# A change to a kernel

A Trainium2 kernel in raw Bass. Each change is traced through the code before it is run; then its result is given, and at the end why.

## The inputs

From the reference program:

~~~python
kernel_name = 'mk_prb_d2_jaxref_r8_d898b8'
~~~

The reference program's inputs, by name, type and shape:

~~~text
L0_attn_x: float32 [4, 512, 256]
L0_attn_w_q: float32 [256, 256]
L0_attn_w_k: float32 [256, 64]
L0_attn_w_v: float32 [256, 64]
L0_attn_w_o: float32 [256, 256]
L0_attn_attn_norm_w: float32 [256]
L0_attn_moe_norm_w: float32 [256]
L0_attn_gate_w: float32 [256, 8]
L0_attn_w1: float32 [8, 256, 128]
L0_attn_w3: float32 [8, 256, 128]
L0_attn_w2: float32 [8, 128, 256]
L0_ffn_W1: float32 [7, 256, 256]
L0_ffn_Wg: float32 [7, 256, 256]
L0_ffn_W2: float32 [7, 256, 256]
L0_ffn_Ws1: float32 [256, 256]
L0_ffn_Wsg: float32 [256, 256]
L0_ffn_Ws2: float32 [256, 256]
L0_ffn_gate_w: float32 [256, 7]
L0_ffn_gate_b: float32 [7]
L0_ffn_biases: float32 [7]
L1_attn_w_qkv: float32 [768, 256]
L1_attn_w_proj: float32 [256, 256]
L1_attn_b_proj: float32 [256]
L1_ffn_W_fc: float32 [1024, 256]
L1_ffn_W_proj: float32 [256, 1024]
~~~

## The kernel

This version passes the check below. Parts that the changes do not touch are left out, as marked.

~~~python
import concourse.bass as bass
from concourse import mybir
from contextlib import ExitStack
F32 = mybir.dt.float32
FR = mybir.dt.float32r
BF16 = mybir.dt.bfloat16
ALU = mybir.AluOpType
ACT = mybir.ActivationFunctionType
AX = mybir.AxisListType
P = 128
B, L, D = 4, 512, 256
NT = L // P
T = B * NT
DK = D // P
HQ, HKV, HD = 16, 4, 16
REP = HQ // HKV
QK = (HQ + HKV) * HD
QKV = QK + HKV * HD
EPS = 1e-5
BIG = -1e30
NE = 8
GW = 8 * (2 * B - 1)
HF, HM = 256, 128
H2, D2 = 8, 32
HID = 1024
HB = HID // P
GROUP = 64
NG = HID * D // P // GROUP
FEPS = 2.0 ** -23
TERN_EDGE = 257 / 512
PARTS = 6
ROWS = PARTS * HD
AUG = ROWS + HD
U0 = 4 * P
class Ring:
    def __init__(self, depth, uses):
        self.depth, self.total = depth, len(uses)
        self.index, self.by, self.count = {}, [], {"act": 0, "dve": 0}
        for r, (name, who) in enumerate(uses):
            self.index[name] = r
            self.count[who] += 1
            self.by.append((who, self.count[who]))
        assert self.total % depth == 0
    def written(self, b, name):
        return self.total * b + self.index[name] + 1
    def full(self, b, name):
        return self.total * (b + 1) + self.index[name] + 1
SHARE = (4, 2, 1, 1)
P1 = [(g, t, range(j, j + SHARE[t])) for g in range(HKV) for t in range(NT) for j in range(0, REP, SHARE[t])]
P2 = [(g, kb, range(j, j + SHARE[3 - kb])) for g in range(HKV) for kb in range(NT)
      for j in range(0, REP, SHARE[3 - kb])]
P2_LAST = [max(n for n, (g, kb, _) in enumerate(P2) if NT * g + kb == s) for s in range(HQ)]
QT_DVE, MT_DVE = (1, 3, 5), (1, 3, 5, 7)
AV_LAG = 2
RING1 = Ring(3, [(("qkv", t), "act") for t in range(NT)]
             + [(("kt", g), "dve") for g in range(HKV)]
             + [(("qt", i), "dve" if i in QT_DVE else "act") for i in range(HQ // 2)]
# ... lines 58 to 60 left out
             + [(("ot", t), "dve") for t in range(NT)]
             + [(("ao", k), "dve") for k in range(DK)]
             + [(("wo", t), "dve") for t in range(NT // 2)])
LAYER2 = ([("kv", t) for t in range(NT)] + [("h", 0), ("q", 0), ("q", 1), ("hi", 0), ("h", 1), ("lo", 0), ("vk", 0)]
          + [("h", 2), ("hi", 1), ("y", 0), ("lo", 1)] + [("o1", t) for t in range(NT)]
          + [("hi", 2), ("h", 3), ("lo", 2), ("y", 1), ("ot", 0), ("ot", 1)]
          + [("hi", 3), ("h", 4), ("lo", 3), ("y", 2), ("hi", 4), ("h", 5), ("lo", 4), ("y", 3)]
          + [("hi", 5), ("h", 6), ("lo", 5), ("y", 4), ("hi", 6), ("h", 7), ("lo", 6), ("y", 5)]
          + [("hi", 7), ("pr", 0), ("pr", 1), ("lo", 7), ("y", 6), ("pr", 2), ("pr", 3), ("y", 7), ("sum", 0), ("fin", 0)])
RING2 = Ring(5, [(s, "act" if s[0] in ("kv", "q") else "dve") for s in LAYER2
                 if s[0] in ("kv", "q", "vk", "h", "o1", "ot", "pr")])
KEEP = 3
SLOTS = 50
PLACES = dict(start=1, qkv=1, rope=4, split0=5, split1=2, qt=(2, 5, 7), p1=(1, 3, 5, 7, 9), p0=1, negm=2, mt=(2, 4), p2=(), av=1, ot=1,
              ao=2, wo=1)
def layer1_body():
    slot = [0]
    body = []
    def experts(n):
        for _ in range(n):
            if slot[0] < SLOTS:
                body.append(("x", slot[0]))
                slot[0] += 1
    experts(PLACES["start"])
    body += [("qkv", t) for t in range(NT)]
    experts(PLACES["qkv"])
    body.append(("rope", 0))
    experts(PLACES["rope"])
    body.append(("split", 0))
    experts(PLACES["split0"])
    body.append(("split", 1))
    body.append(("w", 1))
    experts(PLACES["split1"])
    for g in range(HKV):
        body.append(("kt", g))
    for i in range(HQ // 2):
        body.append(("qt", i))
        if i in PLACES["qt"]:
            experts(1)
    experts(PLACES["p0"])
    for n in range(len(P1)):
        body.append(("p1", n))
        if n % 11 in PLACES["p1"]:
            experts(1)
    body.append(("negm", 0))
    body.append(("w", 2))
    experts(PLACES["negm"])
    for i in range(HQ // 2):
        body.append(("mt", i))
        if i in PLACES["mt"]:
            experts(1)
    for n in range(len(P2)):
        body.append(("p2", n))
        if n in PLACES["p2"]:
            experts(1)
        if n in P2_LAST[AV_LAG:]:
            body.append(("av", P2_LAST.index(n) - AV_LAG))
    experts(PLACES["av"])
    body += [("av", s) for s in range(HQ - AV_LAG, HQ)]
    experts(PLACES["ot"])
    for t in range(NT):
        body.append(("ot", t))
    experts(PLACES["ao"])
    body += [("ao", k) for k in range(DK)]
    experts(PLACES["wo"])
    body += [("wo", t) for t in range(NT // 2)]
    experts(SLOTS)
    body += [("norm", 0)]
    return body
BODY1 = layer1_body()
U_STEPS = [i for i, (name, k) in enumerate(BODY1) if name == "x" and k < 48 and k % 3 == 1]
U_BEFORE = sum(i < BODY1.index(("av", 0)) for i in U_STEPS)
assert not any(BODY1.index(("av", 0)) < i < BODY1.index(("ot", 0)) for i in U_STEPS)
def build(nc, x, cs, mask, ident, tri, w_qkv, w_o, anw, mnw, gate_f, gate_m, gate_b, bias_f,
          w_ffn, w_moe, w_qkv2, b_proj2, w_tern, out):
    ctx, att, first, late, raws, exp, acts = (ExitStack() for _ in range(7))
    def mem(name, shape, dt=F32, where=ctx):
        return where.enter_context(nc.sbuf_tensor(name, shape, dt))
    def sem(name):
        return ctx.enter_context(nc.semaphore(name))
    with ctx:
# ... lines 142 to 165 left out
        wraw = mem("wraw", [P, 6 * HF], F32, exp)
        Wh = [mem(f"Wh{q}", [P, 6 * HF], FR, exp) for q in range(2)]
        Wl = [mem(f"Wl{q}", [P, 6 * HF], FR, exp) for q in range(2)]
# ... lines 169 to 181 left out
        qkv = mem("qkv", [P, NT, QK], F32, att)
        rq = mem("rq", [P, NT, QK], F32, att)
        rt = [mem(f"rt{i}", [P, NT, QK // 2], F32, att) for i in range(2)]
        ks = mem("ks", [P, NT, HKV, PARTS, HD], BF16, att)
# ... lines 186 to 195 left out
        qs = union[:, 0:NT * 7 * D // 2].bitcast(BF16).rearrange("p (t h s c) -> p t h s c", t=NT, h=HQ, s=7)
        q_rot = rq[:, :, 0:D].rearrange("p t (h c) -> p t h c", c=HD)
        k_rot = rq[:, :, D:QK].rearrange("p t (h c) -> p t h c", c=HD)
        PT = [v.rearrange("p (j q) -> p j q", j=REP) for v in
              (union[:, 0:4 * REP * P], union[:, 4 * REP * P:7 * REP * P],
               qkv[:, :, :].rearrange("p t c -> p (t c)")[:, 0:2 * REP * P], union[:, 7 * REP * P:8 * REP * P])]
        gcmp = [union[:, i * T * 64:(i + 1) * T * 64] for i in range(2)]
# ... lines 203 to 207 left out
        ao = mem("ao", [P, NT, D], F32, att)
# ... lines 209 to 239 left out
        o1 = mem("o1", [P, NT, D], F32, acts)
# ... lines 241 to 247 left out
        PS = [ctx.enter_context(nc.psum_tensor(f"PS{i}", [P, 512], F32)) for i in range(8)]
        OACC = PS[3]
        YB, SUMS = PS[5:7], PS[7]
# ... lines 251 to 254 left out
        tr_full, tr_hi, tr_done = map(sem, ["tr_full", "tr_hi", "tr_done"])
        lt_full, lt_out = sem("lt_full"), sem("lt_out")
        log_full, log_out, exp_ready = map(sem, ["log_full", "log_out", "exp_ready"])
        dve_front, dve_body1, pool_front, dve_body2, pool_set = map(
            sem, ["dve_front", "dve_body1", "pool_front", "dve_body2", "pool_set"])
        a_full = [sem("a_full1"), sem("a_full2")]
        a_free = [{w: sem(f"a_free_{w}{i}") for w in ("act", "dve")} for i in (1, 2)]
        rope_re, rope_im, split_h, split_r, split_m, split_l = map(
            sem, ["rope_re", "rope_im", "split_h", "split_r", "split_m", "split_l"])
        pad_zero, negm_ready, sel_done, av_done, o_out, ao_hi = map(
            sem, ["pad_zero", "negm_ready", "sel_done", "av_done", "o_out", "ao_hi"])
        ssq_ready, ve2_ready, r2_ready, hm_ready, x1_added = map(
            sem, ["ssq_ready", "ve2_ready", "r2_ready", "hm_ready", "x1_added"])
        XS = [{n: sem(f"expert_{n}_{i}") for n in ("raw_in", "split", "g_full", "u_full", "silu", "t_done",
                                            "hi_done", "lo_done", "o_full", "acc_done", "w_hi")} for i in ("f", "m")]
        tern_in, tern_abs, tern_sc, tern_sgn, tern_m, tern_ready, tt_full, tt_out = map(
            sem, ["tern_in", "tern_abs", "tern_sc", "tern_sgn", "tern_m", "tern_ready", "tt_full", "tt_out"])
        w2_split, xd_in, biased = map(sem, ["w2_split", "xd_in", "biased"])
        h2_added, sums_full = sem("h2_added"), sem("sums_full")
        ot_hi, relu_done, h_hi, h_sq, h_lo, vs_ready, rs_ready = map(
            sem, ["ot_hi", "relu_done", "h_hi", "h_sq", "h_lo", "vs_ready", "rs_ready"])
        w2_hi, pool_body1, pool_body3, dve_body3 = map(sem, ["w2_hi", "pool_body1", "pool_body3", "dve_body3"])
        for s in XS:
            s["scaled"] = sem("scaled_" + ("f", "m")[XS.index(s)])
        held = [sem("held_act"), sem("held_pool")]
        y_full, y_out, stored, yout_free, acts_set = map(sem, ["y_full", "y_out", "stored", "yout_free", "acts_set"])
        lgT = [c[0:8 * B, 0:L] for c in (gcmp[1], gcmq[1][:, :])]
        block = ctx.enter_context(nc.Block())
        def flat(t):
            return t[:, :, :].rearrange("p k c -> p (k c)")
        tb2, traw2 = (v[:, :, :, :].rearrange("p a g c -> p (a g) c") for v in (tb, traw))
        tabs2, tsc2, tth2 = (v[:, :, :].rearrange("p a g -> p (a g)") for v in (tabs, tscb, tth))
        def rope_views(i):
            def pairs(v):
                return v.rearrange("p t (h c two) -> p t h c two", c=HD // 2, two=2)
            src, dst = pairs(qkv[:, :, :]), pairs(rq[:, :, :])
            shape = [P, NT, HQ + HKV, HD // 2]
            cos, sin = (cs_s[:, c, :, :].rearrange("p t (o c) -> p t o c", o=1).to_broadcast(shape) for c in (0, 1))
            tmp = rt[i][:, :, :].rearrange("p t (h c) -> p t h c", c=HD // 2)
            return src[:, :, :, :, 0], src[:, :, :, :, 1], cos, sin, dst[:, :, :, :, i], tmp
        O_CREDIT = 4
        class Chain:
            def __init__(self, eng, semaphore, base=0):
                self.eng, self.sem, self.base, self.n = eng, semaphore, base, 0
            def __call__(self, instruction):
                instruction.then_inc(self.sem, 1)
                self.n += 1
                self.eng.wait_ge(self.sem, self.base + self.n)
        def hold(eng, counted):
            eng.sem_inc(counted, 1)
        def ring_done(ring, i, b, r):
            who, n = ring.by[r]
            return a_free[i][who], ring.count[who] * b + n + ring.count[who]
        def wait_full(eng, ring, i, b, name):
            eng.wait_ge(a_full[i], ring.full(b, name))
            return PS[ring.index[name] % ring.depth]
        def wait_done(eng, ring, i, b, name):
            eng.wait_ge(*ring_done(ring, i, b, ring.index[name]))
        def take_bank(eng, ring, i, b, name):
            r = ring.index[name]
            if r >= ring.depth:
                eng.wait_ge(*ring_done(ring, i, b, r - ring.depth))
            else:
                who, n = ring.by[ring.total - ring.depth + r]
                eng.wait_ge(a_free[i][who], ring.count[who] * b + n)
            return PS[r % ring.depth]
        def emptied(ins, ring, i, name):
            who, _ = ring.by[ring.index[name]]
            ins.then_inc(a_free[i][who], 1)
        def three(eng, psum, pairs, first=True, last=True):
            n = 0
            for (ah, al, bh, bl) in pairs:
                for lhs, rhs in ((ah, bh), (ah, bl), (al, bh)):
                    ins = eng.matmul(psum, lhs, rhs, start=first and n == 0, stop=last and n == 3 * len(pairs) - 1)
                    n += 1
            return ins
        BANKS = [dict(g=[PS[4]], u=[PS[5], OACC], o=[[PS[6], PS[7]]]),
                 dict(g=[PS[0], PS[1]], u=[PS[2], PS[3]], o=[[PS[4], PS[5]], [PS[6], PS[7]]])]
        BLOCKS = [HF // P, HM // P]
        HALVES = [8 * BLOCKS[0], 8 * BLOCKS[1]]
        def w_view(i, q, which):
            W = (Wh, Wl)[which][q]
            if i == 0:
                v = W[:, :].rearrange("p (m k c) -> p m k c", m=3, k=2)
                return v[:, 0], v[:, 1], v[:, 2]
            v = W[:, 0:4 * HM].rearrange("p (k m c) -> p m k c", m=2, k=2)
            return v[:, 0], v[:, 1], W[:, 4 * HM:4 * HM + D].rearrange("p (k c) -> p k c", k=1)
        def pe_up(eng, i, b, n, m, gate):
# ... lines 343 to 345 left out
            if gate and m == 0 and c == 0:
                eng.wait_ge(s["split"], 2 * b + q + 1)
            eng.wait_ge(s["silu" if gate else "t_done"], HALVES[i] * b + h + 1)
            bank = banks[h % len(banks)]
            j = 0 if gate else 1
# ... lines 351 to 353 left out
            ins = three(eng, bank[:, :], [(wh[:, k, cols], wl[:, k, cols], xTh[:, k, tok], xTl[:, k, tok])
                                          for k in range(DK)])
            ins.then_inc(s["g_full" if gate else "u_full"], 1)
        def pe_down(eng, i, b, n, part):
            s, q = XS[i], n // 4
# ... lines 359 to 370 left out
        def act_silu(eng, i, b, h):
            s = XS[i]
            eng.wait_ge(s["g_full"], HALVES[i] * b + h + 1)
            eng.wait_ge(s["lo_done"], HALVES[i] * b + h + 1)
            g = BANKS[i]["g"]
            eng.activation(hid_t[h % 2][:, :], g[h % len(g)][:, :], ACT.Silu).then_inc(s["silu"], 1)
        def act_hi(eng, i, b, h):
            s, n, m = XS[i], h // BLOCKS[i], h % BLOCKS[i]
            eng.wait_ge(s["t_done"], HALVES[i] * b + h + 1 + len(BANKS[i]["u"]))
            eng.wait_ge(s["o_full"], 16 * b + 2 * n - 2 + O_CREDIT)
            eng.activation(hid_h[n % 2][m][:, :], hid_t[h % 2][:, :], ACT.Copy).then_inc(s["hi_done"], 1)
        def dve_product(eng, i, b, h):
            s = XS[i]
            eng.wait_ge(s["u_full"], HALVES[i] * b + h + 1)
            eng.wait_ge(s["silu"], HALVES[i] * b + h + 1 + len(BANKS[i]["g"]))
            u = BANKS[i]["u"]
            eng.tensor_tensor(hid_t[h % 2][:, :], hid_t[h % 2][:, :], u[h % len(u)][:, :], ALU.mult)\
               .then_inc(s["t_done"], 1)
        def pool_lo(eng, i, b, h):
            s, n, m = XS[i], h // BLOCKS[i], h % BLOCKS[i]
            eng.wait_ge(s["hi_done"], HALVES[i] * b + h + 1)
            eng.tensor_tensor(hid_l[n % 2][m][:, :], hid_t[h % 2][:, :], hid_h[n % 2][m][:, :].bitcast(F32),
                              ALU.subtract).then_inc(s["lo_done"], 1)
        def dve_add(eng, i, b, n, part):
            s, q, c = XS[i], n // 4, n % 4
            eng.wait_ge(s["o_full"], 16 * b + 2 * n + part + 1 + O_CREDIT)
            eng.wait_ge(s["acc_done"], 16 * b + 2 * n + part + 1)
            bank = BANKS[i]["o"][n % len(BANKS[i]["o"])][part]
            for ti in range(2):
                t = NT * c + 2 * part + ti
                w = comb[i][:, t, 2 * b + q:2 * b + q + 1] if isinstance(b, int) else \
                    comb[i][:, t, bass.ds(2 * b + q, 1)]
                ins = eng.scalar_tensor_tensor(out=acc[:, t, :], in0=bank[:, ti * D:(ti + 1) * D], scalar=w,
                                               in1=acc[:, t, :], op0=ALU.mult, op1=ALU.add)
            ins.then_inc(s["acc_done"], 1)
        def expert_step(i, k, who, eng, b, last=False):
            n, s = divmod(k, 6 if i == 0 else 4)
            if i == 1:
                todo = {0: [("g", n + 2, 0), ("silu", n + 2)],
                        1: [("u", n + 2, 0), ("product", n + 2)],
                        2: [("down", n, 0)],
                        3: [("down", n, 1), ("hi", n + 2), ("lo", n + 2), ("add", n, 0), ("add", n, 1)]}[s]
                if last:
                    todo = [step for step in todo if step[1] < 8]
            elif n == 8:
                todo = {0: [("hi", 15), ("lo", 15), ("down", 7, 0)],
                        1: [("down", 7, 1), ("add", 7, 0), ("add", 7, 1)]}[s]
            else:
                todo = {0: [("g", n, 0), ("silu", 2 * n)],
                        1: [("u", n, 0), ("product", 2 * n)],
                        2: [("down", n - 1, 0), ("hi", 2 * n)],
                        3: [("g", n, 1), ("silu", 2 * n + 1), ("lo", 2 * n), ("add", n - 1, 0)],
                        4: [("u", n, 1), ("product", 2 * n + 1)],
                        5: [("down", n - 1, 1), ("hi", 2 * n + 1), ("add", n - 1, 1)]}[s]
                if s == 0 and n > 0:
                    todo = [("lo", 2 * n - 1)] + todo
                if s == 5 and n == 7:
                    todo.remove(("hi", 15))
            for what, a, *r in todo:
                if a < 0:
                    continue
                if who == "pe" and what in ("g", "u"):
                    pe_up(eng, i, b, a, r[0], what == "g")
                elif who == "pe" and what == "down":
                    pe_down(eng, i, b, a, r[0])
                elif who == "act" and what == "silu":
                    act_silu(eng, i, b, a)
                elif who == "act" and what == "hi":
                    act_hi(eng, i, b, a)
                elif who == "dve" and what == "product":
                    dve_product(eng, i, b, a)
                elif who == "pool" and what == "lo":
                    pool_lo(eng, i, b, a)
                elif who == "dve" and what == "add":
                    dve_add(eng, i, b, a, r[0])
        STATS = (22, 25, 28)
        MOE_FIRST, MOE_STEPS = range(-8, 0), 4 * 8
        def bodies(eng):
            with eng.Fori(0, B - 1) as b:
                yield b, False
            yield B - 1, True
# ... lines 452 to 464 left out
        def dve_normalise(eng, f, b):
            eng.wait_ge(rstd_ready, (0, None, B + 1)[f] + b + 1)
            for t in range(NT * b, NT * b + NT):
                ins = eng.tensor_scalar(xn[:, t, :], acc[:, t, :], mv[:, t, 0:1], rstd[:, t:t + 1],
                                        ALU.subtract, ALU.mult)
            ins.then_inc(norm_ready, 1)
        def front_bank(b, k):
            return PS[(DK * b + k) % 6]
# ... lines 473 to 494 left out
        def pe_logits(eng, f, b):
            eng.wait_ge(tr_done, 2 * B * f + DK * (b + 1))
            if b == 0:
                eng.wait_ge(gates_set, 1)
            n, place = 0, slice(8 * (B - 1 - b), 8 * (2 * B - 1 - b))
            for k in range(DK):
                tok = slice(b * L, (b + 1) * L)
                for g, xt in ((gh, xTh), (gl, xTh), (gh, xTl)):
                    ins = eng.matmul(PS[7][0:8 * B, :], g[f][:, k, place], xt[:, k, tok],
                                     start=b == 0 and n == 0, stop=b == B - 1 and n == 5)
                    n += 1
            ins.then_inc(lt_full, 1)
        def pe_logits_back(eng, f):
            eng.wait_ge(lt_out, f + 1)
            for t in range(NT):
                ins = eng.transpose(PS[6][:, t * 8 * B:(t + 1) * 8 * B], lgT[f][:, t * P:(t + 1) * P],
                                    idf[0:8 * B, 0:8 * B])
            ins.then_inc(log_full, 1)
        def act_front(eng, f):
            for b in range(B):
                for k in range(DK):
                    eng.wait_ge(tr_full, 2 * B * f + 2 * b + k + 1)
                    scale = mnw_s[:, k:k + 1] if f == 1 else 1.0
                    eng.activation(xTh[:, k, b * L:(b + 1) * L], front_bank(b, k)[:, :], ACT.Copy,
                                   scale=scale).then_inc(tr_hi, 1)
        def act_route(eng, f):
            eng.wait_ge(log_out, f + 1)
            eng.activation(gexp[:, :, 0:7 + f], glog[:, :, 0:7 + f], ACT.Exp).then_inc(exp_ready, 1)
        def act_logits(eng, f):
            eng.wait_ge(lt_full, B * (f + 1))
            eng.activation(lgT[f], PS[7][0:8 * B, :], ACT.Copy).then_inc(lt_out, 1)
        def dve_front_split(eng, f):
            for b in range(B):
                for k in range(DK):
                    eng.wait_ge(tr_hi, 2 * B * f + 2 * b + k + 1)
                    low, bank = xTl[:, k, b * L:(b + 1) * L], front_bank(b, k)[:, :]
                    high = xTh[:, k, b * L:(b + 1) * L].bitcast(F32)
                    if f == 1:
                        ins = eng.scalar_tensor_tensor(out=low, in0=bank, scalar=mnw_s[:, k:k + 1], in1=high,
                                                       op0=ALU.mult, op1=ALU.subtract)
                    else:
                        ins = eng.tensor_tensor(low, bank, high, ALU.subtract)
                    ins.then_inc(tr_done, 1)
        def dve_route(eng, f, link):
# ... lines 539 to 550 left out
            link(eng.tensor_reduce(small[:, :], glog[:, :, 0:E], AX.X, ALU.max))
            eng.tensor_tensor(glog[:, :, 0:E], glog[:, :, 0:E], row(small[:, :]), ALU.subtract).then_inc(log_out, 1)
            eng.wait_ge(exp_ready, f + 1)
            link(eng.tensor_reduce(small[:, :], gexp[:, :, 0:E], AX.X, ALU.add))
# ... lines 555 to 574 left out
            link(ins)
            if f == 0:
                eng.memset(comb[0][:, :, 7:8], 1.0)
        def split_weights(who, eng, i, b, j):
            s, W, n = XS[i], j % 2, (6 * HF, 4 * HM + D)[i]
            if who == "act":
                eng.wait_ge(s["raw_in"], 32 * b + 16 * j + 16)
                if j > 0:
                    eng.wait_ge(s["o_full"], 16 * b + 8 * (j - 1) + O_CREDIT)
                eng.activation(Wh[W][:, 0:n], wraw[:, 0:n], ACT.Copy).then_inc(s["w_hi"], 1)
            else:
                eng.wait_ge(s["w_hi"], 2 * b + j + 1)
                eng.tensor_tensor(Wl[W][:, 0:n], wraw[:, 0:n], Wh[W][:, 0:n].bitcast(F32), ALU.subtract)\
                   .then_inc(s["split"], 1)
        def load_expert(sp, i, b, j):
            s, n = XS[i], (6 * HF, 4 * HM + D)[i]
            if j > 0:
                sp.wait_ge(s["split"], 2 * b + j)
            src = (w_ffn, w_moe)[i]
            row = src[2 * b + j] if isinstance(b, int) else src[bass.ds(2 * b + j, 1)].rearrange("o p c -> p (o c)")
            sp.dma_start(wraw[:, 0:n], row).then_inc(s["raw_in"], 16)
        @block.sync
        def _(sp):
# ... lines 598 to 601 left out
            def load_columns(parts, b, loaded):
                for part, own in zip((xTh, xTl), parts):
                    cols = slice(b * L, (b + 1) * L) if isinstance(b, int) else bass.ds(b * L, L)
                    sp.dma_start(own[:, :, :].bitcast(F32), part[:, :, :].bitcast(F32)[:, :, cols])\
                        .then_inc(loaded, 16)
# ... lines 607 to 609 left out
            with sp.Fori(0, B - 1) as b:
                load_expert(sp, 0, b, 1)
                sp.wait_ge(a_full[0], RING1.full(b, ("qkv", NT - 1)))
                load_columns((xc_h, xc_l), b + 1, xc_in)
                load_expert(sp, 0, b, 2)
            load_expert(sp, 0, B - 1, 1)
            load_expert(sp, 0, B - 1, 2)
            sp.wait_ge(XS[0]["split"], NE + 1)
            load_expert(sp, 1, 0, 0)
            sp.wait_ge(hm_ready, B)
            sp.dma_start(wq2[:, :], w_qkv2).then_inc(l2_in, 16)
            sp.dma_start(traw[:, :, :, :].rearrange("p a g c -> p (a g c)"), w_tern).then_inc(l2_in, 16)
# ... lines 622 to 635 left out
        def _(act):
# ... lines 637 to 651 left out
            act.activation(idb[:, :], idf[:, :], ACT.Copy)
            act.activation(mask_s[:, :], mask_f[:, :], ACT.Copy).then_inc(const_set, 1)
            for k in range(DK):
                ins = act.activation(wa_raw[:, k, :], wa_raw[:, k, :], ACT.Copy, scale=anw_s[:, k:k + 1])
# ... lines 656 to 659 left out
            act.activation(gh[0][:, :, :], graw[:, 0], ACT.Copy)
            act.activation(gh[1][:, :, :], graw[:, 1], ACT.Copy).then_inc(const_set, 1)
            split_weights("act", act, 0, 0, 0)
            act_front(act, 0)
# ... lines 664 to 666 left out
            with act.Fori(0, B) as b:
                for name, k in BODY1:
# ... lines 669 to 680 left out
                    elif (name, k) == ("split", 0):
                        act.wait_ge(rope_re, b + 1)
                        act.wait_ge(rope_im, b + 1)
                        for t in range(NT):
                            src = rq[:, t, 0:D].rearrange("p (h o c) -> p h o c", o=1, c=HD)
                            act.activation(qs[:, t, :, 0:3, :], src.to_broadcast([P, HQ, 3, HD]), ACT.Copy)
                        for slot in (0, 3, 5):
                            ins = act.activation(ks[:, :, :, slot, :], k_rot, ACT.Copy)
                        ins.then_inc(split_h, 1)
                    elif (name, k) == ("split", 1):
                        act.wait_ge(split_r, b + 1)
                        for slot in (3, 4):
                            act.activation(qs[:, :, :, slot, :], q_rot, ACT.Copy)
                        for slot in (1, 4):
                            ins = act.activation(ks[:, :, :, slot, :], k_rot, ACT.Copy)
                        ins.then_inc(split_m, 1)
                    elif name == "qt" and k not in QT_DVE:
                        bank = wait_full(act, RING1, 0, b, (name, k))
                        emptied(act.activation(qT[0:ROWS, 2 * k:2 * k + 2, :],
# ... lines 700 to 706 left out
                    elif name == "p2":
# ... lines 708 to 710 left out
                        if g > 0 and heads[0] == 0:
                            act.wait_ge(av_done, HQ * b + s - 3)
                        emptied(act.activation(PT[kb][:, heads[0]:heads[-1] + 1, :],
                                               bank[:, 0:len(heads) * w].rearrange("p (j q) -> p j q", q=w),
                                               ACT.Exp, scale=HD ** -0.5), RING1, 0, (name, k))
                    elif name == "ao":
                        bank = wait_full(act, RING1, 0, b, (name, k))
                        act.activation(aoT_h[:, k, :], bank[:, :], ACT.Copy).then_inc(ao_hi, 1)
                    elif name == "wo":
                        wait_done(act, RING1, 0, b, (name, k))
                        for t in (2 * k, 2 * k + 1):
                            act.activation(oTs[:, t, 0:D], x1[:, t, :], ACT.Square, accum_out=ssq[:, t:t + 1])\
                               .then_inc(ssq_ready, 1)
            act.wait_ge(XS[0]["o_full"], 16 * B + O_CREDIT)
            split_weights("act", act, 1, 0, 0)
# ... lines 726 to 759 left out
            with act.Fori(0, B) as b:
                for name, k in LAYER2:
# ... lines 762 to 778 left out
                    elif name == "ot":
                        bank = wait_full(act, RING2, 1, b, (name, k))
                        act.activation(oT_h[:, k, :], bank[:, :], ACT.Copy).then_inc(ot_hi, 1)
        @block.gpsimd
        def _(pool):
# ... lines 784 to 788 left out
            def pool_rstd(before, b):
                mine = slice(NT * b, NT * b + NT)
                pool.wait_ge(var_ready, before + b + 1)
                pool.tensor_tensor(rstd[:, mine], var_e[:, mine], halves[:, 0:NT], ALU.pow).then_inc(rstd_ready, 1)
# ... lines 793 to 807 left out
            pool.tensor_tensor(wa_l[:, :, :], wa_raw, wa_h[:, :, :].bitcast(F32), ALU.subtract)
            pool.tensor_tensor(wo_l[:, :, :], wo_raw, wo_h[:, :, :].bitcast(F32), ALU.subtract).then_inc(weights_set, 1)
            with pool.Fori(0, B) as b:
                for name, k in BODY1:
                    if name == "x":
                        expert_step(0, k, "pool", pool, b)
                    elif name == "w":
                        split_weights("pool", pool, 0, b, k)
                    elif name == "rope":
                        wait_done(pool, RING1, 0, b, ("qkv", NT - 1))
                        even, odd, cos, sin, dst, tmp = rope_views(1)
                        pool.tensor_tensor(dst, even, sin, ALU.mult)
                        pool.tensor_tensor(tmp, odd, cos, ALU.mult).then_inc(pool_body1, 1)
                        pool.wait_ge(pool_body1, b + 1)
                        pool.tensor_tensor(dst, dst, tmp, ALU.add).then_inc(rope_im, 1)
                        pool.wait_ge(rope_re, b + 1)
                        hold(pool, held[1])
                        pool.memset(qs[:, :, :, 6, :], 0.0).then_inc(pad_zero, 1)
                    elif name == "av":
                        kb = k % NT
                        pool.wait_ge(*ring_done(RING1, 0, b, RING1.index[("p2", P2_LAST[k])]))
                        hold(pool, held[1])
                        diag = PT[kb][:, :, 0:P]
                        pool.affine_select(out=diag, in_=diag, compare_op=ALU.is_ge, fill=0.0, base=0,
                                           pattern=[[0, REP], [1, P]], channel_multiplier=-1).then_inc(sel_done, 1)
                    elif name == "norm":
                        pool.wait_ge(ve2_ready, b + 1)
                        pool.tensor_tensor(r2[:, :], ve2[:, :], halves[:, 0:NT], ALU.pow).then_inc(r2_ready, 1)
            split_weights("pool", pool, 1, 0, 0)
            for k in MOE_FIRST:
                expert_step(1, k, "pool", pool, 0)
            for b, last in bodies(pool):
                for k in range(MOE_STEPS):
# ... lines 841 to 845 left out
                    if k == 9:
                        pool.wait_ge(w2_hi, b + 1)
                        pool.tensor_tensor(flat(wq2_l)[:, bass.ds(b * 512, 512)], wq2[:, bass.ds(b * 512, 512)],
                                           flat(wq2_h).bitcast(F32)[:, bass.ds(b * 512, 512)], ALU.subtract)\
# ... lines 850 to 887 left out
        def _(dve):
# ... lines 889 to 891 left out
                dve.sem_inc(XS[i]["t_done"], len(BANKS[i]["u"]))
# ... lines 893 to 904 left out
            link(dve.tensor_tensor(small[:, :], small[:, :], rstd[:, :], ALU.mult))
            dve.tensor_scalar(var_e[:, :], small[:, :], EPS, None, ALU.add).then_inc(var_ready, 1)
            dve_front_split(dve, 0)
            dve_route(dve, 0, link)
            with dve.Fori(0, B) as b:
                chain = Chain(dve, dve_body1, CHAIN1 * b)
                for name, k in BODY1:
                    if name == "x":
                        expert_step(0, k, "dve", dve, b)
                    elif name == "rope":
                        wait_done(dve, RING1, 0, b, ("qkv", NT - 1))
                        even, odd, cos, sin, dst, tmp = rope_views(0)
                        dve.tensor_tensor(dst, even, cos, ALU.mult)
                        chain(dve.tensor_tensor(tmp, odd, sin, ALU.mult))
                        dve.tensor_tensor(dst, dst, tmp, ALU.subtract).then_inc(rope_re, 1)
                    elif (name, k) == ("split", 0):
                        dve.wait_ge(split_h, b + 1)
                        dve.tensor_tensor(q_rot, q_rot, qs[:, :, :, 0, :], ALU.subtract)
                        dve.tensor_tensor(k_rot, k_rot, ks[:, :, :, 0, :], ALU.subtract)\
                           .then_inc(split_r, 1)
                    elif (name, k) == ("split", 1):
                        dve.wait_ge(split_m, b + 1)
                        dve.tensor_tensor(qs[:, :, :, 5, :], q_rot, qs[:, :, :, 3, :], ALU.subtract)
                        dve.tensor_tensor(ks[:, :, :, 2, :], k_rot, ks[:, :, :, 1, :], ALU.subtract)\
                           .then_inc(split_l, 1)
# ... lines 930 to 950 left out
                    elif name == "negm":
                        pads = qs[:, :, :, 6, :]
                        wait_done(dve, RING1, 0, b, ("p1", len(P1) - 1))
                        dve.wait_ge(pad_zero, b + 1)
                        chain(dve.tensor_scalar(mx[:, :, :], mx[:, :, :], -1.0, None, ALU.mult))
# ... lines 956 to 1005 left out
                    def groups(v):
                        return v[:, gs].rearrange("p (g o) -> p g o", o=1).to_broadcast([P, 16, GROUP])
# ... lines 1008 to 1080 left out
        def _(pe):
# ... lines 1082 to 1091 left out
            with pe.Fori(0, B) as b:
                for name, k in BODY1:
# ... lines 1094 to 1146 left out
                    elif name == "p2":
                        g, kb, heads = P2[k]
                        if k == 0:
                            wait_done(pe, RING1, 0, b, ("mt", HQ // 2 - 1))
                            wait_done(pe, RING1, 0, b, ("mt", HQ // 2 - 2))
                        bank = take_bank(pe, RING1, 0, b, (name, k))
                        w = L - kb * P
# ... lines 1154 to 1157 left out
                    elif name == "av":
                        g, kb = divmod(k, NT)
                        if kb == 0:
                            pe.wait_ge(o_out, HKV * b + g + 1)
                        if k == 0:
                            pe.wait_ge(XS[0]["t_done"], 2 * 8 * b + U_BEFORE + len(BANKS[0]["u"]))
                        pe.wait_ge(sel_done, HQ * b + k + 1)
                        for j in range(REP):
                            ins = pe.matmul(OACC[32 * j:32 * j + 32, kb * P:L], vaug[:, kb, g, :],
# ... lines 1167 to 1176 left out
                    elif name == "ao":
                        if k == 0:
                            wait_done(pe, RING1, 0, b, ("ot", NT - 1))
                        bank = take_bank(pe, RING1, 0, b, (name, k))
                        for t in range(NT):
                            ins = pe.transpose(bank[:, t * P:(t + 1) * P], ao[:, t, k * P:(k + 1) * P], idf[:, :])
                        ins.then_inc(a_full[0], 1)
                    elif name == "wo":
                        if k == 0:
                            wait_done(pe, RING1, 0, b, ("ao", DK - 1))
                        bank = take_bank(pe, RING1, 0, b, (name, k))
                        for t in (2 * k, 2 * k + 1):
# ... lines 1189 to 1218 left out
            with pe.Fori(0, B) as b:
                for name, k in LAYER2:
# ... lines 1221 to 1268 left out
                    elif name == "pr":
                        if k == 0:
                            wait_done(pe, RING2, 1, b, ("ot", DK - 1))
                        bank = take_bank(pe, RING2, 1, b, (name, k))
                        three(pe, bank[:, 0:D], [(oT_h[:, c, tok], oT_l[:, c, tok], wq2_h[:, c, 3 * D:4 * D],
# ... lines 1274 to 1290 left out
                            ins = pe.matmul(SUMS[:, t:t + 1], h2sum[:, t * P:(t + 1) * P], ones[:, :],
                                            start=True, stop=True)
                        ins.then_inc(sums_full, 1)
CHAIN1, CHAIN2, CHAIN3 = 11, 8, 6
def kernel(**inputs):
    import numpy as np
    import concourse.bacc as bacc
    from concourse.bass_utils import run_bass_kernel_spmd as run
    a = {n[3:] if n.startswith("L0_") else n: np.asarray(v) for n, v in inputs.items()}
    def rows(w):
        return np.ascontiguousarray(w.reshape(-1, P, w.shape[-1]).transpose(1, 0, 2))
    def experts(per_expert):
        e = [np.concatenate([m.reshape(P, -1) for m in ms], 1) for ms in per_expert]
        return np.ascontiguousarray(np.stack(e + e[:1]))
    inv = (np.float32(1.0) / np.float32(10000.0) ** (np.arange(HD // 2, dtype=np.float32) / np.float32(HD // 2)))
    ang = np.arange(L, dtype=np.float32)[:, None] * inv.astype(np.float32)[None, :]
    cs = np.stack([np.cos(ang), np.sin(ang)]).astype(np.float32).reshape(2, NT, P, HD // 2).transpose(2, 0, 1, 3)
    low = np.arange(P)[:, None] >= np.arange(P)[None, :]
    tri = np.broadcast_to(np.arange(8)[None, :] < np.arange(8)[:, None], (P, 8, 8))
    def pad(v, n, before=0):
        return np.pad(v, [(0, 0)] * (v.ndim - 1) + [(before, n - before - v.shape[-1])])
    ffn = [(rows(w1), rows(wg), rows(w2)) for w1, wg, w2 in
           list(zip(a["ffn_W1"], a["ffn_Wg"], a["ffn_W2"])) + [(a["ffn_Ws1"], a["ffn_Wsg"], a["ffn_Ws2"])]]
    moe = [(w1[:P], w3[:P], w1[P:], w3[P:], w2) for w1, w3, w2 in zip(a["attn_w1"], a["attn_w3"], a["attn_w2"])]
    w_fc = a["L1_ffn_W_fc"].reshape(HB, P, D).transpose(1, 0, 2).reshape(P, -1)
    w_pr = a["L1_ffn_W_proj"].reshape(DK, P, HID).transpose(1, 0, 2).reshape(P, -1)
    arrays = {
        "x": a["attn_x"], "cs": cs, "mask": np.where(low, 0.0, BIG).astype(np.float32),
        "ident": np.eye(P, dtype=np.float32), "tri": tri.astype(np.float32),
        "w_qkv": rows(np.concatenate([a["attn_w_q"], a["attn_w_k"], a["attn_w_v"]], 1)),
        "w_o": rows(a["attn_w_o"]),
        "anw": a["attn_attn_norm_w"].reshape(DK, P).T, "mnw": a["attn_moe_norm_w"].reshape(DK, P).T,
        "gate_f": rows(pad(a["ffn_gate_w"], GW, 8 * (B - 1))), "gate_m": rows(pad(a["attn_gate_w"], GW, 8 * (B - 1))),
        "gate_b": pad(a["ffn_gate_b"], 8), "bias_f": pad(a["ffn_biases"], 8),
        "w_ffn": experts(ffn), "w_moe": experts(moe),
        "w_qkv2": rows(np.concatenate([a["L1_attn_w_qkv"].T, a["L1_attn_w_proj"].T], 1)).reshape(P, -1),
        "b_proj2": a["L1_attn_b_proj"], "w_tern": np.concatenate([w_fc, w_pr], 1),
    }
    nc = bacc.Bacc("TRN2", target_bir_lowering=False, num_devices=1)
    feeds, args = {}, {}
    for name, v in arrays.items():
        feeds[name + "_dram"] = v = np.ascontiguousarray(v)
        args[name] = nc.dram_tensor(name + "_dram", v.shape, mybir.dt.from_np(v.dtype), kind="ExternalInput").ap()
    out = nc.dram_tensor("out_dram", (B, L, D), F32, kind="ExternalOutput").ap()
    build(nc, out=out, **args)
    return run(nc, [feeds], core_ids=[0]).results[0]["out_dram"]
~~~

## The check

Each version is built for the chip and then run in the instruction-level simulator with its race detector on. The run must end, and the outputs must be finite and agree with the reference within bounds. A version can fail by a data race, a semaphore race, a deadlock, NaN or inf, wrong values, a read of memory that it has not written, or a refusal by the build. The simulator fills memory that was never written with NaN and refuses most reads of bytes that still belong to an earlier tile.

## Change 1, to the kernel above

~~~diff
--- before.py
+++ after.py
@@ -51,6 +51,7 @@
       for j in range(0, REP, SHARE[3 - kb])]
 P2_LAST = [max(n for n, (g, kb, _) in enumerate(P2) if NT * g + kb == s) for s in range(HQ)]
 QT_DVE, MT_DVE = (1, 3, 5), (1, 3, 5, 7)
+ACT_TILES = 2
 AV_LAG = 2
 RING1 = Ring(3, [(("qkv", t), "act") for t in range(NT)]
              + [(("kt", g), "dve") for g in range(HKV)]
@@ -71,7 +72,7 @@
                  if s[0] in ("kv", "q", "vk", "h", "o1", "ot", "pr")])
 KEEP = 3
 SLOTS = 50
-PLACES = dict(start=1, qkv=1, rope=4, split0=5, split1=2, qt=(2, 5, 7), p1=(1, 3, 5, 7, 9), p0=1, negm=2, mt=(2, 4), p2=(), av=1, ot=1,
+PLACES = dict(w1=0, w2=32, start=1, qkv=1, rope=4, split0=5, split1=2, qt=(2, 5, 7), p1=(1, 3, 5, 7, 9), p0=1, negm=2, mt=(2, 4), p2=(), av=1, ot=1,
               ao=2, wo=1)
 def layer1_body():
     slot = [0]
@@ -89,7 +90,6 @@
     body.append(("split", 0))
     experts(PLACES["split0"])
     body.append(("split", 1))
-    body.append(("w", 1))
     experts(PLACES["split1"])
     for g in range(HKV):
         body.append(("kt", g))
@@ -100,10 +100,14 @@
     experts(PLACES["p0"])
     for n in range(len(P1)):
         body.append(("p1", n))
+        for j, at in ((1, PLACES["w1"]), (2, PLACES["w2"])):
+            if n == at:
+                body.append(("w", j))
+            if n in (at + 2, at + 5, at + 8):
+                body.append(("wl", 3 * j + (n - at - 2) // 3))
         if n % 11 in PLACES["p1"]:
             experts(1)
     body.append(("negm", 0))
-    body.append(("w", 2))
     experts(PLACES["negm"])
     for i in range(HQ // 2):
         body.append(("mt", i))
@@ -196,6 +200,8 @@
         qs = union[:, 0:NT * 7 * D // 2].bitcast(BF16).rearrange("p (t h s c) -> p t h s c", t=NT, h=HQ, s=7)
         q_rot = rq[:, :, 0:D].rearrange("p t (h c) -> p t h c", c=HD)
         k_rot = rq[:, :, D:QK].rearrange("p t (h c) -> p t h c", c=HD)
+        def q_tile(t):
+            return rq[:, t, 0:D].rearrange("p (h o c) -> p h o c", o=1, c=HD).to_broadcast([P, HQ, 3, HD])
         PT = [v.rearrange("p (j q) -> p j q", j=REP) for v in
               (union[:, 0:4 * REP * P], union[:, 4 * REP * P:7 * REP * P],
                qkv[:, :, :].rearrange("p t c -> p (t c)")[:, 0:2 * REP * P], union[:, 7 * REP * P:8 * REP * P])]
@@ -575,7 +581,7 @@
             link(ins)
             if f == 0:
                 eng.memset(comb[0][:, :, 7:8], 1.0)
-        def split_weights(who, eng, i, b, j):
+        def split_weights(who, eng, i, b, j, piece=None):
             s, W, n = XS[i], j % 2, (6 * HF, 4 * HM + D)[i]
             if who == "act":
                 eng.wait_ge(s["raw_in"], 32 * b + 16 * j + 16)
@@ -584,8 +590,10 @@
                 eng.activation(Wh[W][:, 0:n], wraw[:, 0:n], ACT.Copy).then_inc(s["w_hi"], 1)
             else:
                 eng.wait_ge(s["w_hi"], 2 * b + j + 1)
-                eng.tensor_tensor(Wl[W][:, 0:n], wraw[:, 0:n], Wh[W][:, 0:n].bitcast(F32), ALU.subtract)\
-                   .then_inc(s["split"], 1)
+                cols = slice(0, n) if piece is None else slice(piece * n // 3, (piece + 1) * n // 3)
+                ins = eng.tensor_tensor(Wl[W][:, cols], wraw[:, cols], Wh[W][:, cols].bitcast(F32), ALU.subtract)
+                if piece in (None, 2):
+                    ins.then_inc(s["split"], 1)
         def load_expert(sp, i, b, j):
             s, n = XS[i], (6 * HF, 4 * HM + D)[i]
             if j > 0:
@@ -681,19 +689,15 @@
                     elif (name, k) == ("split", 0):
                         act.wait_ge(rope_re, b + 1)
                         act.wait_ge(rope_im, b + 1)
-                        for t in range(NT):
-                            src = rq[:, t, 0:D].rearrange("p (h o c) -> p h o c", o=1, c=HD)
-                            act.activation(qs[:, t, :, 0:3, :], src.to_broadcast([P, HQ, 3, HD]), ACT.Copy)
+                        for t in range(ACT_TILES):
+                            act.activation(qs[:, t, :, 0:3, :], q_tile(t), ACT.Copy)
                         for slot in (0, 3, 5):
                             ins = act.activation(ks[:, :, :, slot, :], k_rot, ACT.Copy)
                         ins.then_inc(split_h, 1)
                     elif (name, k) == ("split", 1):
                         act.wait_ge(split_r, b + 1)
-                        for slot in (3, 4):
-                            act.activation(qs[:, :, :, slot, :], q_rot, ACT.Copy)
-                        for slot in (1, 4):
-                            ins = act.activation(ks[:, :, :, slot, :], k_rot, ACT.Copy)
-                        ins.then_inc(split_m, 1)
+                        act.activation(qs[:, :, :, 3, :], q_rot, ACT.Copy)
+                        act.activation(ks[:, :, :, 1, :], k_rot, ACT.Copy).then_inc(split_m, 1)
                     elif name == "qt" and k not in QT_DVE:
                         bank = wait_full(act, RING1, 0, b, (name, k))
                         emptied(act.activation(qT[0:ROWS, 2 * k:2 * k + 2, :],
@@ -811,8 +815,8 @@
                 for name, k in BODY1:
                     if name == "x":
                         expert_step(0, k, "pool", pool, b)
-                    elif name == "w":
-                        split_weights("pool", pool, 0, b, k)
+                    elif name == "wl":
+                        split_weights("pool", pool, 0, b, k // 3, k % 3)
                     elif name == "rope":
                         wait_done(pool, RING1, 0, b, ("qkv", NT - 1))
                         even, odd, cos, sin, dst, tmp = rope_views(1)
@@ -918,11 +922,18 @@
                         chain(dve.tensor_tensor(tmp, odd, sin, ALU.mult))
                         dve.tensor_tensor(dst, dst, tmp, ALU.subtract).then_inc(rope_re, 1)
                     elif (name, k) == ("split", 0):
+                        for t in range(ACT_TILES, NT):
+                            dve.wait_ge(rope_im, b + 1)
+                            ins = dve.tensor_copy(qs[:, t, :, 0:3, :], q_tile(t))
+                        chain(ins)
                         dve.wait_ge(split_h, b + 1)
                         dve.tensor_tensor(q_rot, q_rot, qs[:, :, :, 0, :], ALU.subtract)
                         dve.tensor_tensor(k_rot, k_rot, ks[:, :, :, 0, :], ALU.subtract)\
                            .then_inc(split_r, 1)
                     elif (name, k) == ("split", 1):
+                        dve.wait_ge(split_r, b + 1)
+                        dve.tensor_copy(qs[:, :, :, 4, :], q_rot)
+                        dve.tensor_copy(ks[:, :, :, 4, :], k_rot)
                         dve.wait_ge(split_m, b + 1)
                         dve.tensor_tensor(qs[:, :, :, 5, :], q_rot, qs[:, :, :, 3, :], ALU.subtract)
                         dve.tensor_tensor(ks[:, :, :, 2, :], k_rot, ks[:, :, :, 1, :], ALU.subtract)\
@@ -1291,7 +1302,7 @@
                             ins = pe.matmul(SUMS[:, t:t + 1], h2sum[:, t * P:(t + 1) * P], ones[:, :],
                                             start=True, stop=True)
                         ins.then_inc(sums_full, 1)
-CHAIN1, CHAIN2, CHAIN3 = 11, 8, 6
+CHAIN1, CHAIN2, CHAIN3 = 12, 8, 6
 def kernel(**inputs):
     import numpy as np
     import concourse.bacc as bacc
~~~

### Trace

1. Hunks in order.
 - `ACT_TILES = 2` is new; `PLACES` gains `w1=0, w2=32`.
 - `layer1_body`: `("w", 1)` and `("w", 2)` move into the P1 loop, and `("wl", 3..8)` are added.
 - `q_tile(t)`: a broadcast view of `rq`, shape [P, 16, 3, 16].
 - `split_weights`: the non-ACT half gets `piece`; it touches `Wl`, `wraw` and `split`.
 - ACT split 0 writes `qs` slots 0:3 only for tiles 0 and 1. ACT split 1 writes slot 3 of `qs` and slot 1 of `ks`.
 - Pool answers `wl` instead of `w`.
 - DVE split 0 copies tiles 2 and 3 under `rope_im`, with one chain call. DVE split 1 copies slot 4 of `qs` and `ks` under `split_r`.
 - `CHAIN1` goes from 11 to 12.

2. P1 length: per g the shares 4, 2, 1, 1 give 1+2+4+4 = 11 entries, so 44 in all. `("w",1)` falls at n=0 and its `wl` 3, 4, 5 at n=2, 5, 8. `("w",2)` falls at n=32 and its `wl` 6, 7, 8 at n=34, 37, 40. `k // 3` gives 1 or 2 and `k % 3` gives pieces 0, 1, 2. With n = 1536 the columns are 0:512, 512:1024 and 1024:1536, so `Wl` is fully covered.

3. Does `w1` come early enough for expert half 1? Expert slots before P1 number 1+1+4+5+2+3+1 = 17 (x0..x16). In P1, x17 follows n=1, x20 follows n=7, x21 follows n=9 and x24 follows n=16. Step x24 is n=4, q=1, whose gate waits `split` ≥ 2b+2. The last piece stands at n=8, before x24 on Pool. The middle trip b=1 asks for 4: the initial split gives 1, body 0 adds two, and `w1` of body 1 adds one. The count fits.

4. Can `w2` wait for ever? ACT waits `o_full` ≥ 16b + 8 + 4. With the credit of 4, that is met by `down(3,1)`, at n=4, s=5, which is x29. Slots x0..x31 are emitted before P1 entry 32: 17 + 5 + 5 + 5 = 32. x29 follows P1 entry 27, so its producer precedes the `w2` position on every queue. `load_expert(sp, 0, b, 2)` waits `split` ≥ 2b+2, supplied by `wl` 5 at n=8. The last body, b=3, makes the same wait with 8, also supplied there. No cycle appears in the printed waits.

5. Could `wraw` be reloaded while pieces 0 or 1 still read it? Only piece 2 increments `split`. The Trainium skill says Pool queues are FIFO and each Q7 core takes its shares in order; an instruction completes when all eight cores have drained. Completion of piece 2 on every core therefore implies each core finished pieces 0 and 1. No piece reads what another wrote. For `Wl[1]`, `w_hi` follows ACT's `o_full` wait of 16b+4, so the preceding body's readers are finished. This reload is ordered.

6. Are all `qs` bytes still produced? Tiles 0 and 1 of slots 0:3 come from ACT, tiles 2 and 3 from DVE, slot 3 from ACT, slot 4 from DVE, slot 5 from DVE, slot 6 from the Pool memset. `ks` slots 0, 3, 5 and 1 come from ACT, 4 and 2 from DVE. The residual values match the former assignment: slots 3 and 4 both hold the bf16 of the first residual. The PE consumers are left out; `split_l` comes after the slot 4 copies on DVE.

7. Operands of the new copies: `tensor_copy` on SBUF F32 to BF16, 128 partitions, [16,3,16] or [4,16,16] free dims. A step of 0 on a source is the same shape ACT reads. Nothing here is illegal.

8. Does DVE overwrite `union` while the previous body's PE reads `PT`? PE issues `av` before `ot`, `ao`, `wo` and the next `qkv`, and matmuls complete in program order. DVE `rope` waits for the `qkv` banks' evacuation. That closes the reuse of `union`.

9. Who orders the DVE copies of `q_tile(2)` and `q_tile(3)` after the rotation? The even elements of `rq` are written by `dve.tensor_tensor(dst, dst, tmp, ALU.subtract).then_inc(rope_re, 1)`. The odd ones are written by Pool, ending in `rope_im`. `q_tile` reads both. The new code waits only `dve.wait_ge(rope_im, b + 1)`.

10. Does `rope_im` imply `rope_re`? Pool increments `rope_im` on its add after waiting only the qkv banks and `pool_body1`; its `pool.wait_ge(rope_re, b + 1)` comes later. So `rope_im` can be met with `rope_re` still pending.

11. Does any DVE wait between the two supply it? Between `rope` and `split 0` lie x2..x5. On DVE, x2 is empty, x3 has `add` with n=-1 and is skipped, x4 is `product(1)`, x5 has `add` -1 and is skipped. `product(1)` waits `u_full` and `silu`. `u(1)` on PE waits the initial `t_done` credit or older products; `silu(1)` on ACT follows `hi(0)`, which needs `product(0)`, issued at x1 before `rope`. None depends on `rope_re`; ACT's own `rope_re` wait is at split 0, after x3. The same holds for b = 0, 2 and 3.

12. Does same-queue order suffice? The Trainium skill warns that the DRAIN does not make a same-engine read-after-write safe, and that AWS's compiler treats it as needing a semaphore. It also reports that one intervening DVE op removed the stale read on silicon, and `product(1)` does intervene; that is a timing observation, not an ordering edge. The kernel consistently waits on DVE's own semaphores at a distance: `dve_add` waits `acc_done`, `negm` waits its own P1 evacuation, and the new split 1 waits `split_r` across five expert steps. Previously DVE first read `rq` after `split_h`, which carried ACT's `rope_re` wait.

13. Remaining places. `chain(ins)` covers both copies before `q_rot` is subtracted in place, and `split_h` covers ACT's tiles 0 and 1. Split 1 reads after `split_r`, incremented by the second subtract, which follows the first in order. The extra chain call per body fits `CHAIN1` 11 to 12.

14. Weighing: the weight pieces, their placement and slot coverage close. The open access is the DVE read of the even elements in `rq[:, 2:4, 0:D]` against the DVE write that signals `rope_re`, with no wait from one to the other. It occurs in body 0 already, before any value could be compared. The likely result is a reported data race; a pass remains possible if the detector accepts DVE queue order across an intervening instruction.

Verdict before the run: it fails with a data race (chance of passing: 27 in 100).

### Result

The version failed with a data race.

~~~text
RaceCondition: Single-core race (core 0)
READ(rq) without proper synchronization with prior op WRITE(rq) which is DVE instruction #84, but this READ is only synchronized with DVE instructions through #83.
Prior Instruction I-1672 : DVE TensorTensor wait:S[dve_body1]>=R[DVE_tmp_1669] out=[dt.float32@rq_set:[[1280, 128], [2, 640]]] in=[dt.float32@rq_set:[[1280, 128], [2, 640]], dt.float32@rt0_set:[[640, 128], [1, 640]]] op=AluOpType.subtract  update:S[rope_re]++1
Current Instruction I-1681 : DVE TensorCopy wait:S[rope_im]>=R[DVE_tmp_1678] out=[dt.bfloat16@union_set+3584:[[8192, 128], [112, 16], [1, 48]]] in=[dt.float32@rq_set+640:[[1280, 128], [16, 16], [0, 3], [1, 16]]] 
~~~

## Trying a fix

Steps 9 to 11 found it: I-1681, the `TensorCopy` of `q_tile(2)` (offset 640), waits only for `rope_im`, while the rotation's subtract I-1672, DVE #84, signals `rope_re`; DVE is covered only through #83. The repair must wait for that signal before the first copy.

~~~diff
--- before.py
+++ after.py
@@ -923,4 +923,5 @@
                         dve.tensor_tensor(dst, dst, tmp, ALU.subtract).then_inc(rope_re, 1)
                     elif (name, k) == ("split", 0):
+                        dve.wait_ge(rope_re, b + 1)
                         for t in range(ACT_TILES, NT):
                             dve.wait_ge(rope_im, b + 1)
~~~

`rope_re` rises once per body, on the subtract already issued, so the wait for b + 1 cannot block and orders both copies after the even elements. `rope_im` still covers the odd ones. No semaphore count or `CHAIN1` changes. The run stopped in body 0, so later accesses are unproven: the weight pieces, and the slot 4 copies against left-out readers. The printed waits appear to order them, which makes a pass likely. Chance of passing: 87 in 100.

The patched version passed the check.

The run confirms that the missing wait was the fault and that no second one was hidden in what the check sees; the patched version was not run on a chip. The patch cures the race: it adds the completion wait on the subtract and gives up only the freedom of the copies to start before that subtract has completed. The added wait can hold DVE until then, but not for ever; "cannot block" above is true only in that sense. The weight pieces and the slot 4 copies passed with the whole, not alone.

## Why change 1 failed

The rule that decides the case comes from the run: program order on DVE does not count as synchronization for a read after a write, even with an instruction between. The Trainium skill's Vector engine page agrees that the DRAIN does not make it safe.

Before the change DVE's first read of the rotated `rq` stood behind `split_h`, raised only after ACT's `rope_re` wait.

Harm on a chip is unclear: the same page measured that one intervening DVE op removed the stale read, but on other operands.

The trace in hindsight. Steps 9 to 12 decided it. One sentence of step 12 is too wide: DVE's rotation subtract already read `rq` before `split_h`, behind its own chain wait; what came first after `split_h` was the read of the rotated values. Step 7 leaves out the shape of the `ks` copy, whose free dims are [4, 4, 16].

Recounted: 17 slots before P1, x24 after n=16, x29 after n=27, 32 slots before `w2`, and `product(1)` at x4 between rope and split 0. The failing run settles step 14's doubt about the checker: an intervening DVE instruction does not order the read. Step 11 passes over the `lo_done` wait of `silu(1)`. Pool's `lo(0)` stands after Pool's own `rope_re` wait, so step 11 also needs a starting count of `lo_done` that lets `silu(1)` run before `lo(0)`; the lines that set it are left out, and the failing run agrees with it.

The patched version keeps every other line of the change, so its pass agrees with steps 2 to 8 and 13 on the weight pieces, the slot 4 copies and the `CHAIN1` total, though it tests none of them alone. The `CHAIN1` total in step 13 rests partly on left-out chain calls, and step 6 on left-out PE consumers.

To carry over. When work moves to the engine that produced part of its input, list every writer of the bytes read and check a completion wait for each, the engine's own write included (for that one, a wait or an explicit drain); a wait on the other writer's semaphore covers it only if that writer waited first.
